# A change to a kernel

A Trainium2 kernel in raw Bass. Each change is traced through the code before it is run; then its result is given, and at the end why.

## The inputs

From the reference program:

~~~python
kernel_name = 'mk_adaln_ffn_d2_seqx_r8_3db213'
~~~

The reference program's inputs, by name, type and shape:

~~~text
x: float32 [128, 32, 256]
itok_B_0_7: int32 [128]
fside_8xS_0: float32 [8, 32]
itok_B_0_6: int32 [128]
L0_cond_weights: float32 [8, 32, 32]
L0_ffn_gate_w: float32 [8, 256]
L0_ffn_w1: float32 [8, 176, 256]
L0_ffn_w2: float32 [8, 256, 176]
L0_ffn_w3: float32 [8, 176, 256]
L0_ffn_sw1: float32 [352, 256]
L0_ffn_sw2: float32 [256, 352]
L0_ffn_sw3: float32 [352, 256]
L1_cond_W: float32 [256, 256]
L1_cond_A: float32 [8, 16, 256]
L1_cond_Bm: float32 [8, 256, 16]
L1_cond_scalings: float32 [8]
L1_ffn_w_gating: float32 [2, 256, 1024]
L1_ffn_w_linear: float32 [1024, 256]
~~~

## The kernel

This version passes the check below. Parts that the changes do not touch are left out, as marked.

~~~python
from contextlib import ExitStack
import numpy as np
import concourse.bass as bass
from concourse import mybir
F32 = mybir.dt.float32
F32R = mybir.dt.float32r
BF16 = mybir.dt.bfloat16
F16 = mybir.dt.float16
F8 = mybir.dt.float8e4
I32 = mybir.dt.int32
ALU = mybir.AluOpType
ACT = mybir.ActivationFunctionType
AX = mybir.AxisListType
P = 128
BATCH, CH, D = 128, 32, 256
TOK = BATCH * CH
TILES = TOK // P
GT = 4
GTOK = GT * P
GROUPS = TILES // GT
BPT = P // CH
E, INNER = 8, 176
SHARED = 2 * INNER
REST = INNER - P
LO_AT = 64
# ... lines 26 to 29 left out
KC = D // P
HID = 1024
HC = HID // P
SLOT_TILES = 2 * TILES + E
PAIRS = SLOT_TILES // 2
USED_TILES = 2 * TILES + E - 1
WORDS = SLOT_TILES // 8
W_STEPS = PAIRS // 2 - 2
# ... lines 38 to 43 left out
FIRST_LANES = 36
POOL_PLACES = 28
SPREAD = 2
GATHERS = 3
# ... lines 48 to 55 left out
def tiles_of(i):
    return min(2, USED_TILES - 2 * i)
def adaln_ffn(nc, front_in, pick_in, adapters, consts, table, x, gate, sw13, sw2, rw13, rw2, l1w, scal, wgate, wlin, out, kept, slots_out):
# ... lines 59 to 63 left out
    with ctx:
        base = [(nc.sbuf_base + 63) // 64 * 64]
        def at(name, shape, dt, place=None):
            place = base if place is None else place
            size = int(np.prod(shape[1:])) * mybir.dt.size(dt)
            t = nc.alloc_sbuf_tensor_at(name, shape, dt, offset=place[0])
            place[0] += (size + 63) // 64 * 64
            return t
# ... lines 72 to 81 left out
        tword = at("tword", [1, WORDS], I32)
# ... lines 83 to 86 left out
        prod = at("prod", [P, GT, CH, E], F32, early)
        early[0] = base[0] + 4 * KC * SHARED * 4
        front = at("front", [P, TILES + E], I32, early)
        pick = at("pick", [E, BATCH + CH + 2], I32, early)
        hot_out = at("hot_out", [E, BATCH], F32, early)
        xtr_last = at("xtr_last", [P, GT, D], F32, early)
        bias = at("bias", [P, TILES], F32, early)
        gatew = at("gatew", [P, KC, E], F32, early)
        gate4 = at("gate4", [P, KC, HALF, COLS], F32, early)
        lraw = at("lraw", [P, 2, P], F32, early)
        scl = at("scl", [P, 1], F32, early)
        spare = at("spare", [P, 1], F32, early)
        idi = at("idi", [P, BATCH], I32, early)
        w13h = at("w13h", [P, E, KC * SHARED], F32R)
        assert early[0] <= base[0], (early[0], base[0])
        w13l = at("w13l", [P, E, KC * SHARED], F32R)
        swst = at("swst", [P, KC * 2 * SHARED], F32, [base[0]])
        sw2st = at("sw2st", [P, 3 * D], F32, [base[0] + 8 * KC * SHARED])
        w2h = at("w2h", [P, E, 2 * D], F32R)
        w2l = at("w2l", [P, E, 2 * D], F32R)
        after_routed = base[0]
        w13raw = at("w13raw", [P, E, KC * SHARED], F32, [after_routed - 8 * 2 * D * E - 4 * KC * SHARED * E])
        w2raw = at("w2raw", [P, E, 2 * D], F32, [after_routed - 4 * 2 * D * E])
        xt_at = base[0]
        xtT = at("xtT", [P, GROUPS - 1, KC, GTOK], F32)
        pf = [xt_at]
        places = at("places", [P, ENTRIES, SLOT_TILES], F16, pf)
        lanes_rest = at("lanes_rest", [P, ENTRIES - FIRST_LANES, P], F16, pf)
        assert pf[0] <= xt_at + 16 * KC * GTOK, pf
        xtL = at("xtL", [P, GROUPS - 2, KC, GTOK], F32R, [xt_at])
        rings_at = base[0]
        hidden_at = rings_at + 4 * GT * D
        top_at = (nc.sbuf_usable_end - 8 * (KC * 2 * SHARED + 3 * D)) // 64 * 64
        top = [top_at]
        sw13h = at("sw13h", [P, KC, 2 * SHARED], F32R, top)
        sw13l = at("sw13l", [P, KC, 2 * SHARED], F32R, top)
        sw2h = at("sw2h", [SC, 3, D], F32R, top)
        sw2l = at("sw2l", [SC, 3, D], F32R, top)
        pr = [xt_at]
# ... lines 126 to 135 stand in the diff
        silr = at("silr", [P, 2, INNER], F32, pr)
        hr = at("hr", [P, 3, P], F32, pr)
        hrh = at("hrh", [P, 2, 2, P], F32R, pr)
        hrl = at("hrl", [P, 2, P], F32R, pr)
        assert pr[0] <= rings_at + 40 * GTOK, (pr[0], rings_at)
        pr = [rings_at + 40 * GTOK]
        yr = at("yr", [P, 2, 2 * D], F32, pr)
        after_rings = pr[0]
        pc = [after_rings]
        l1h = at("l1h", [P, 4, D], F32R, pc)
        l1l = at("l1l", [P, 4, D], F32R, pc)
        wg8 = at("wg8", [P, KC, 2, HID], F8, pc)
        wl8 = at("wl8", [P, HC, D], F8, pc)
        px = [pc[0]]
        xtL_last = at("xtL_last", [P, KC, GTOK], F32R, [px[0]])
        xtT_last = at("xtT_last", [P, KC, GTOK], F32, px)
        xsh = at("xsh", [P, 2, KC, GTOK], F32R, px)
        assert px[0] <= top_at, (px[0], top_at)
        xtr = at("xtr", [P, GROUPS - 1, GT, D], F32, [rings_at])
        routing_at = rings_at + 4 * (GROUPS - 1) * GT * D
        def xtr_of(g):
            return xtr[:, g] if g < GROUPS - 1 else xtr_last[:, :, :]
        def xT_of(g):
            return xtT[:, g] if g < GROUPS - 1 else xtT_last[:, :, :]
        def x_hi_of(i):
            return xsh[:, i % 2 if i <= EARLY else 0]
        def x_lo_of(i):
            return xtL[:, i] if i < EARLY else xsh[:, 1] if i == EARLY else xtL_last[:, :, :]
        def hidden(name, place):
            return (at("sil" + name, [SC, 2, GTOK], F32, place), at("hsf" + name, [SC, 2, GTOK], F32, place),
                    at("hsh" + name, [SC, 3, GTOK], F32R, place), at("hsl" + name, [SC, 3, GTOK], F32R, place))
        ps_ = [hidden_at]
        hidden_s = hidden("", ps_)
        assert ps_[0] <= routing_at, (ps_[0], routing_at)
        pl = [rings_at]
        hidden_late = hidden("_late", pl)
        assert pl[0] <= rings_at + 40 * GTOK, (pl[0], rings_at)
        pq = [routing_at]
        lanes_first = at("lanes_first", [P, FIRST_LANES, P], F16, [routing_at])
# ... lines 175 to 192 left out
        onesb = at("onesb", [P, P], BF16, pq)
        ohb = at("ohb", [P, E, TILES], BF16, pq)
        lanei = at("lanei", [P, ENTRIES], I32, pq)
        placei = at("placei", [P, ENTRIES], I32, pq)
        pq = [max(pq[0], routing_at + 2 * P * FIRST_LANES)]
        seq = at("seq", [P, P], F16, pq)
        lanef = at("lanef", [P, ENTRIES], F16, pq)
        placef = at("placef", [P, ENTRIES], F32, pq)
        placeh = at("placeh", [P, ENTRIES], F16, pq)
        assert pq[0] <= pc[0], (pq[0], pc[0])
        te1 = at("te1", [1, SLOT_TILES, E], F32, te_at)
        te2 = at("te2", [1, SLOT_TILES], F32, te_at)
        te3 = at("te3", [1, SLOT_TILES], F32, te_at)
        words = at("words", [1, WORDS], F32, te_at)
        q = [after_routed - 8 * (KC * SHARED * E + 2 * D * E)]
        ga = at("ga", [P, 2, GT, D], F32, q)
        gb = at("gb", [P, 2, GT, D], F32, q)
        xm = at("xm", [P, 2, GT, D], F32, q)
        xmh = at("xmh", [P, KC, GTOK], F32R, q)
        xml = at("xml", [P, KC, GTOK], F32R, q)
        xaf = at("xaf", [P, GTOK], F32, q)
        xah = at("xah", [P, GTOK], F32R, q)
        xal = at("xal", [P, GTOK], F32R, q)
        h8 = at("h8", [P, 2, KC, GTOK], F8, q)
        gel = at("gel", [P, 2, GTOK], BF16, q)
        ff1 = at("ff1", [P, 2, GTOK], BF16, q)
        actb = at("actb", [P, 4, GTOK], BF16, q)
        act8 = at("act8", [P, HC, GTOK], F8, q)
        ob = at("ob", [P, GT, D], BF16, q)
        fin = at("fin", [P, 2, GT, D], F32, q)
        assert q[0] <= after_routed
        bank = [psum(f"bank{i}", [P, 512]) for i in range(8)]
        S = {}
        def s(name):
            if name not in S:
                S[name] = sem(name)
            return S[name]
        for name in ("ids_in front_in pick_in table_in const_in shapes_in gate_in sw_in hot_ready rows_ready c_link c_prep out_ready bias_made bias_ready "
                     "cond_done xt_ready T_done xtT_ready gate_spread raw_done raw_kept logit_psum "
# ... lines 232 to 238 stand in the diff
            s(name)
        x_first = [sem(f"x_first{h}") for h in range(2)]
        x_in = [sem(f"x_in{g}") for g in range(GROUPS)]
        rw_in = [sem(f"rw_in{e}") for e in range(E)]
        kept_early = [sem(f"kept_early{g}") for g in range(GROUPS - 2)]
        kept_late = sem("kept_late")
        xg_in = [sem(f"xg_in{k}") for k in range(GATHERS)]
        y_out = [sem(f"y_out{k}") for k in range(2)]
        st_in = [sem(f"st_in{k}") for k in range(2)]
        first_in = [sem(f"first_in{j}") for j in range(GT)]
        yg_in = [sem(f"yg_in{k}") for k in range(2)]
        o_out = [sem(f"o_out{k}") for k in range(2)]
        ident = cst[:, C_ID:C_ID + P]
        def picks(t0, t1):
            shape = [P, t1 - t0, CH, E]
            return (tabr[:, :, :].unsqueeze(1).broadcast_to(shape),
                    hot[:, t0:t1, :].unsqueeze(2).broadcast_to(shape))
        block = ctx.enter_context(nc.Block())
        @block.sync
        def _(sp):
            sp.dma_start(tabr[:, :, :].rearrange("p j e -> p (j e)"), table).then_inc(s("table_in"), 16)
            sp.dma_start(xres[:, 0:2, :], x_t[0][:, 0:2, :]).then_inc(x_first[0], 16)
            sp.dma_start(cst[:, 0:C_BLK], consts[:, 0:C_BLK]).then_inc(s("shapes_in"), 16)
            def load_x(g):
                sp.dma_start(xres[:, g * GT:(g + 1) * GT, :], x_t[g]).then_inc(x_in[g], 16)
            def load_expert(e):
                for raw, src in ((w13raw, rw13), (w2raw, rw2)):
                    sp.dma_start(raw[:, e, :], src[:, e, :]).then_inc(rw_in[e], 16)
            def keep(g):
                sp.wait_ge(s("xt_ready"), g * GT + GT)
                sp.dma_start(kept_t[g], xtr_of(g)).then_inc(kept_early[g] if g < GROUPS - 2 else kept_late, 16)
            for g in range(1, 5):
                load_x(g)
            sp.dma_start(swst[:, :], sw13).then_inc(s("sw_in"), 16)
            sp.dma_start(sw2st[:, :], sw2).then_inc(s("sw_in"), 16)
            for g in range(5, GROUPS):
                load_x(g)
            sp.dma_start(cst[:, C_BLK:C_COLS], consts[:, C_BLK:C_COLS]).then_inc(s("const_in"), 16)
            sp.dma_start(idi[:, :], adapters.partition_broadcast(P)).then_inc(s("ids_in"), 16)
# ... lines 278 to 297 left out
            for i in range(PAIRS):
                if i % 2 == 0 and i // 2 < W_STEPS:
                    load_step(i // 2)
                sp.wait_ge(s("y_kept"), i + 1)
                n = tiles_of(i)
                sp.dma_start(slots_out_t[:, 2 * i:2 * i + n, :], yr[:, i % 2].rearrange("p (j f) -> p j f", j=2)[:, 0:n]).then_inc(y_out[i % 2], 16)
            for k in range(2):
                sp.wait_ge(y_out[k], 16 * PAIRS // 2)
# ... lines 306 to 313 left out
            for n, (j0, j1, _) in enumerate(LAST):
                if n == 1:
                    continue
                sp.wait_ge(s("last_ready"), n + 1)
                sp.dma_start(out_t[GROUPS - 1][:, j0:j1, :], fin[:, 1, j0:j1, :]).then_inc(o_out[1], 16)
            sp.wait_ge(o_out[0], 16 * (GROUPS // 2 + 1))
            sp.wait_ge(o_out[1], 16 * (GROUPS // 2 - 1 + len(LAST)))
        @block.gpsimd
        def _(pool):
            pool.memset(onesb[:, :], 1.0).then_inc(s("c_prep"), 1)
            pool.memset(segm[:, :, :], 1.0).then_inc(s("c_prep"), 1)
            pool.wait_ge(s("c_prep"), 2)
            pool.memset(segm[:, :, 0:1], 0.0).then_inc(s("c_prep"), 1)
            pool.memset(gate4[:, :, :, :], 0.0).then_inc(s("gate_spread"), 1)
            pool.wait_ge(s("pick_in"), 16)
            pool.tensor_scalar(hot_out[:, :], pick[:, 0:BATCH], pick[:, BATCH + CH:BATCH + CH + 1].bitcast(F32),
                              pick[:, BATCH + CH + 1:].bitcast(F32), ALU.is_equal, ALU.mult).then_inc(s("out_ready"), 1)
            pool.wait_ge(s("gate_in"), 32)
            pool.wait_ge(s("gate_spread"), 1)
            for m in range(HALF):
                pool.tensor_copy(gate4[:, :, m, m * E:(m + 1) * E], gatew[:, :, :]).then_inc(s("gate_spread"), 1)
            pool.wait_ge(s("sw_in"), 32)
            for k in range(KC):
                pool.tensor_copy(sw13h[:, k, :], swst[:, k * 2 * SHARED:(k + 1) * 2 * SHARED]).then_inc(s("sw_hi"), 1)
            def shared_x_hi(i):
                pool.wait_ge(s("xtT_ready"), i * 2 + 2)
                pool.tensor_copy(x_hi_of(i).rearrange("p a b -> p (a b)"), xT_of(i)[:, :, :].rearrange("p a b -> p (a b)")
                                 ).then_inc(s("xs_hi"), 1)
            shared_x_hi(0)
            pool.tensor_copy(sw2h[:, :, :].rearrange("p a b -> p (a b)"), sw2st[0:SC, :]).then_inc(s("sw_hi"), 1)
            shared_x_hi(1)
            pool.wait_ge(s("r_digits"), 1)
            for c in range(POOL_PLACES):
                t = c % TILES
                if c % 28 == 0:
                    pool.wait_ge(s("u_done"), (c // 28 + 1) * 3)
                pool.tensor_scalar(places[:, c, :], cst[:, C_J:C_J + SLOT_TILES], placef[:, c:c + 1],
                                   cst[:, C_TOKEN + t:C_TOKEN + t + 1], ALU.is_equal, ALU.mult).then_inc(s("r_places"), 1)
            pool.wait_ge(s("r_perm"), 1)
# ... lines 353 to 365 stand in the diff
                    pool.indirect_dma_start(out=buf[:, g % 2, j, :], out_offset=None, in_=slots_out,
                                            in_offset=bass.IndirectOffsetOnAxis(slot[:, k, g * GT + j:g * GT + j + 1], 0)
                                            ).then_inc(yg_in[g % 2] if g else first_in[j], 16)
            def gather(g):
                pool.wait_ge(s("comb_done"), (g - 1) * GT)
                for j in range(GT):
                    pool.wait_ge(s("gate_done"), (g - 2) * HC + 2 * j + 1)
                    gather_tile(g, j)
            def final(g):
                for h in range(2 if g < GROUPS - 2 else 1):
                    pool.wait_ge(s("ob_ready"), g * 2 + h + 1)
                    if h == 0 and g >= 2:
                        pool.wait_ge(o_out[g % 2], 16 * (g // 2))
                    pool.tensor_tensor(fin[:, g % 2, 2 * h:2 * h + 2, :].rearrange("p a b -> p (a b)"),
                                       xm[:, g % 2, 2 * h:2 * h + 2, :].rearrange("p a b -> p (a b)"),
                                       ob[:, 2 * h:2 * h + 2, :].rearrange("p a b -> p (a b)"), ALU.add
                                       ).then_inc(s("fin_ready"), 1)
            gather_tile(0, 0)
            pool.wait_ge(s("u_done"), EARLY * 3 + 2)
            gather_tile(0, 1)
            pool.wait_ge(s("u_done"), EARLY * 3 + 3)
            gather_tile(0, 2)
            pool.wait_ge(s("z_done"), EARLY * 2 + 1)
            gather_tile(0, 3)
            for j in range(GT - 1):
                pool.wait_ge(s("u_done"), EARLY * 3 + 4 + j)
                gather_tile(1, j)
            pool.wait_ge(s("xm_T"), 1)
            gather_tile(1, 3)
            for g in range(GROUPS):
                if g >= 1:
                    final(g - 1)
                if g + 2 < GROUPS:
                    gather(g + 2)
        @block.scalar
        def _(act):
            act.dma_start(front[:, :], front_in).then_inc(s("front_in"), 16)
            act.dma_start(pick[:, :], pick_in).then_inc(s("pick_in"), 16)
            act.dma_start(xres[:, 2:GT, :], x_t[0][:, 2:GT, :]).then_inc(x_first[1], 16)
# ... lines 405 to 413 left out
            def shared_x_hi(i):
# ... lines 415 to 418 left out
                act.activation(x_hi_of(i).rearrange("p a b -> p (a b)"), xT_of(i)[:, :, :].rearrange("p a b -> p (a b)"),
                               ACT.Copy).then_inc(s("xs_hi"), 1)
            def keep_xT(i):
                for c in range(KC):
                    act.wait_ge(s("T_done"), i * KC + c + 1)
                    act.activation(xT_of(i)[:, c, :], bank[6 + c][:, :], ACT.Copy).then_inc(s("xtT_ready"), 1)
            def keep_raw(h):
                act.wait_ge(s("raw_done"), h + 1)
                act.activation(lraw[:, h, :], bank[4 + h][:, 0:P], ACT.Copy).then_inc(s("raw_kept"), 1)
            act.wait_ge(s("bias_made"), 1)
            act.activation(bias[:, :], bank[5][:, 0:TILES], ACT.Copy).then_inc(s("bias_ready"), 1)
# ... lines 430 to 441 left out
            def shared_h_hi(i, c, buffers=hidden_s, first=False):
# ... lines 443 to 447 left out
                act.activation(hsh[0:rows, c, :], hsf[0:rows, b, :], ACT.Copy).then_inc(s("hh_ready"), 1)
# ... lines 449 to 456 left out
            def routed_weight_hi(i):
                act.wait_ge(rw_in[i], 32)
                act.activation(w13h[:, i, :], w13raw[:, i, :], ACT.Copy)
                act.activation(w2h[:, i, :], w2raw[:, i, :], ACT.Copy).then_inc(s("rw_hi"), 1)
# ... lines 461 to 481 left out
            shared_x_hi(2)
            routed_weight_hi(2)
            act.wait_ge(kept_late, 16 * 2)
            def token_places(c0, c1):
                for c in range(c0, c1):
                    t = c % TILES
                    act.wait_ge(s("r_equal"), c - POOL_PLACES + 1)
                    act.activation(places[:, c, :], places[:, c, :], ACT.Copy, scale=cst[:, C_TOKEN + t:C_TOKEN + t + 1]
                                   ).then_inc(s("r_scaled"), 1)
            shared_act(1)
            shared_x_hi(3)
            routed_weight_hi(3)
            routed_weight_hi(4)
            shared_act(2)
            shared_x_hi(4)
            for e in range(5, E):
                routed_weight_hi(e)
            shared_act(3)
            shared_x_hi(5)
            token_places(28, 36)
            shared_act(4, between=((36, 44), (44, 54), (54, ENTRIES)))
            shared_x_hi(6)
            shared_act(5)
            def routed_x_hi(i, k):
                act.wait_ge(s("xr_T"), i + 1)
                n = tiles_of(i) * KC * P
                act.activation(xgh[:, k, 0:n], bank[3 - k][:, 0:n], ACT.Copy).then_inc(s("xr_hi"), 1)
            def routed_silu(i):
                for j in range(tiles_of(i)):
                    act.wait_ge(s("up_done"), 2 * i + j + 1)
                    act.activation(silr[:, j, :], bank[j][:, 0:INNER], ACT.Silu).then_inc(s("silr_ready"), 1)
            def routed_h_hi(i):
                act.wait_ge(s("hr_T"), i + 1)
                n = tiles_of(i)
                act.activation(hrh[:, 0:n, 0, :], bank[4][:, 0:n * P].rearrange("p (a b) -> p a b", a=n), ACT.Copy
                               ).then_inc(s("hr_hi"), 1)
                act.activation(hrh[:, 0:n, 1, :], bank[7][:, 0:P].unsqueeze(1).broadcast_to([P, n, P]), ACT.Copy
                               ).then_inc(s("hr_hi"), 1)
            def routed_y(i, k, first=False):
# ... lines 521 to 528 stand in the diff
            def routed(i, k, first=False):
                routed_h_hi(i - 1)
                routed_x_hi(i + 1, k)
                routed_silu(i)
                routed_y(i - 1, k, first)
            def second_hi(q):
                act.wait_ge(s("l1_in"), 16)
                act.activation(l1h[:, q, :], l1st[:, q, :], ACT.Copy).then_inc(s("l1_hi"), 1)
            for i in range(1, PAIRS - 1):
                routed(i, (i + 1) % 2, i <= 2)
                if 4 <= i < 4 + L1_PARTS:
                    second_hi(i - 4)
            routed_h_hi(PAIRS - 2)
            routed_silu(PAIRS - 1)
            routed_y(PAIRS - 2, 0)
            routed_h_hi(PAIRS - 1)
            routed_y(PAIRS - 1, 1)
            shared_act(EARLY, hidden_late)
            shared_x_hi(EARLY + 1)
            shared_act(EARLY + 1, hidden_late)
            def x_hi(g, first=False):
                act.wait_ge(s("xm_T"), g + 1)
                if not first:
                    act.wait_ge(s("H_done"), g * 2)
                for c in range(KC):
                    act.activation(xmh[:, c, :], bank[4 + c][:, :], ACT.Copy).then_inc(s("xm_hi"), 1)
            def xa_hi(g):
                act.wait_ge(s("xa_m"), g + 1)
                act.activation(xah[:, :], xaf[:, :], ACT.Copy).then_inc(s("xa_hi"), 1)
            def gelu(g, c, first=False):
                b = c % 2
                act.wait_ge(s("gate_done"), g * HC + c + 1)
                if not first or c >= 2:
                    act.wait_ge(s("act_ready"), g * HC + c - 1)
                act.activation(gel[:, b, :], bank[b][:, :], ACT.Gelu_apprx_tanh).then_inc(s("gel_ready"), 1)
                act.wait_ge(s("up2_done"), g * HC + c + 1)
                act.activation(ff1[:, b, :], bank[2 + b][:, :], ACT.Copy).then_inc(s("ff1_ready"), 1)
            def down_out(g, h, first=False):
                act.wait_ge(s("down_done"), g * 2 + h + 1)
                if not first:
                    act.wait_ge(s("fin_ready"), g * 2 - 1 + h)
                act.activation(ob[:, 2 * h:2 * h + 2, :].rearrange("p a b -> p (a b)"), bank[6 + h][:, :],
                               ACT.Copy).then_inc(s("ob_ready"), 1)
            def last_out():
                g = GROUPS - 1
                down_out(g - 1, 1)
                for n, (j0, j1, b) in enumerate(LAST):
# ... lines 576 to 580 left out
                    act.activation(ob[:, j0:j1, :].rearrange("p a b -> p (a b)"),
                                   bank[b][:, 0:(j1 - j0) * D], ACT.Copy).then_inc(s("ob_ready"), 1)
# ... lines 583 to 604 left out
        def _(dve):
# ... lines 606 to 626 left out
            def shared_x_lo(i):
# ... lines 628 to 630 left out
                elif i <= 1:
# ... lines 632 to 683 left out
            def add_shared(i, halves=range(2)):
                for h in halves:
                    dve.wait_ge(s("z_done"), i * 2 + h + 1)
                    rows = xres[:, bass.ds(i * GT + 2 * h, 2), :].rearrange("p a b -> p (a b)")
                    dve.tensor_tensor(rows, rows, bank[6 + h][:, :], ALU.add).then_inc(s("z_added"), 1)
            def routed_weight_lo(i):
                dve.wait_ge(s("rw_hi"), i + 1)
                for raw, hi, lo in ((w13raw, w13h, w13l), (w2raw, w2h, w2l)):
                    ins = dve.tensor_tensor(lo[:, i, :], raw[:, i, :], hi[:, i, :].bitcast(F32), ALU.subtract)
                ins.then_inc(s("rw_split"), 1)
# ... lines 694 to 765 left out
            def one_hot_lanes(c0, c1):
                dst = lanes_first[:, c0:c1, :] if c1 <= FIRST_LANES else lanes_rest[:, c0 - FIRST_LANES:c1 - FIRST_LANES, :]
                dve.tensor_tensor(dst, seq[:, :].unsqueeze(1).broadcast_to([P, c1 - c0, P]),
# ... lines 769 to 796 left out
            dve.tensor_copy(tword[:, :], words[:, :]).then_inc(s("r_expert"), 1)
            dve.tensor_copy(placeh[:, :], placei[:, :])
            dve.wait_ge(s("r_expert"), 1)
# ... lines 800 to 841 left out
            hidden_lo(5, 2)
            routed_weight_lo(7)
            def routed_x_lo(i, k):
                dve.wait_ge(s("xr_hi"), i + 1)
                n = tiles_of(i) * KC * P
                dve.tensor_tensor(xgl[:, k, 0:n], bank[3 - k][:, 0:n], xgh[:, k, 0:n].bitcast(F32),
                                  ALU.subtract).then_inc(s("xr_split"), 1)
            def routed_mul(i):
                for j in range(tiles_of(i)):
                    dve.wait_ge(s("silr_ready"), 2 * i + j + 1)
                    dve.tensor_tensor(hr[:, j, :], silr[:, j, 0:P], bank[j][:, INNER:INNER + P], ALU.mult)
                    dve.tensor_tensor(hr[:, 2, j * LO_AT:j * LO_AT + REST], silr[:, j, P:INNER], bank[j][:, INNER + P:2 * INNER],
                                      ALU.mult).then_inc(s("hr_ready"), 1)
            def routed_h_lo(i):
                dve.wait_ge(s("hr_hi"), 2 * i + 1)
                n = tiles_of(i)
                dve.tensor_tensor(hrl[:, 0:n, :], bank[4][:, 0:n * P].rearrange("p (a b) -> p a b", a=n),
                                  hrh[:, 0:n, 0, :].bitcast(F32), ALU.subtract).then_inc(s("hr_split"), 1)
                dve.wait_ge(s("hr_hi"), 2 * i + 2)
                spare = slice(LO_AT, LO_AT + REST)
                for j, own, other in ((0, slice(0, REST), spare), (1, spare, slice(0, REST)))[0:n]:
                    ins = dve.tensor_tensor(hrh[other, j, 1, :], bank[7][own, 0:P], hrh[own, j, 1, :].bitcast(F32), ALU.subtract)
                ins.then_inc(s("hr_split"), 1)
            dve.wait_ge(s("hs_split"), EARLY * 3)
            routed_x_lo(0, 0)
            add_shared(EARLY - 1)
            routed_x_lo(1, 1)
            link(dve.tensor_scalar(hr[:, 2, :], ident[:, 0:P], 0.0, None, ALU.mult))
            routed_mul(0)
            shared_x_lo(EARLY)
            def cast_step(p):
                dve.wait_ge(st_in[p % 2], 32 * (p // 2 + 1))
                at_g, at_l = p * WG_COLS, p * WL_COLS
                dve.tensor_scalar(wg8[:, :, :, :].rearrange("p a b c -> p (a b c)")[:, at_g:at_g + WG_COLS],
                                  wgst[:, p % 2, :], FP8_MAX, -FP8_MAX, ALU.min, ALU.max, saturate=False)
                dve.tensor_scalar(wl8[:, :, :].rearrange("p a b -> p (a b)")[:, at_l:at_l + WL_COLS],
                                  wlst[:, p % 2, :], FP8_MAX, -FP8_MAX, ALU.min, ALU.max, saturate=False
                                  ).then_inc(s("w_cast"), 1)
            def second_lo(q):
                dve.wait_ge(s("l1_hi"), q + 1)
                dve.tensor_tensor(l1l[:, q, :], l1st[:, q, :], l1h[:, q, :].bitcast(F32), ALU.subtract
                                  ).then_inc(s("l1_ready"), 1)
            for i in range(1, PAIRS - 1):
                routed_h_lo(i - 1)
                routed_x_lo(i + 1, (i + 1) % 2)
                routed_mul(i)
                if i % 2 == 0 and 2 <= i < 2 + 2 * W_STEPS:
                    cast_step((i - 2) // 2)
                if i % 2 == 1 and 5 <= i < 5 + 2 * L1_PARTS:
                    second_lo((i - 5) // 2)
            routed_h_lo(PAIRS - 2)
            routed_mul(PAIRS - 1)
            routed_h_lo(PAIRS - 1)
            shared_mul(EARLY, buffers=hidden_late)
            shared_x_lo(EARLY + 1)
            add_shared(EARLY)
            def combine_a(g, k, j):
                dve.scalar_tensor_tensor(ga[:, k, j, :], ga[:, k, j, :], prob[:, 0, bass.ds(g * GT + j, 1)],
                                         xres[:, bass.ds(g * GT + j, 1), :].rearrange("p a b -> p (a b)"),
                                         ALU.mult, ALU.add).then_inc(s("comb_a"), 1)
            def combine_b(g, k, j):
                dve.wait_ge(s("comb_a"), g * GT + j + 1)
                dve.scalar_tensor_tensor(xm[:, k, j, :], gb[:, k, j, :], prob[:, 1, bass.ds(g * GT + j, 1)],
                                         ga[:, k, j, :], ALU.mult, ALU.add).then_inc(s("comb_done"), 1)
            def gathered(g, k):
                dve.wait_ge(yg_in[k], g * 64 + 64 * k)
            def x_lo(g):
                for c in range(KC):
                    dve.wait_ge(s("xm_hi"), g * KC + c + 1)
                    dve.tensor_tensor(xml[:, c, :], bank[4 + c][:, :], xmh[:, c, :].bitcast(F32),
                                      ALU.subtract).then_inc(s("xm_split"), 1)
            def xa_mask(g):
                nb = GT * BPT
                dve.wait_ge(s("xa_done"), g + 1)
                dve.tensor_tensor(xaf[:, :].rearrange("p (b c) -> p b c", b=nb), bank[4][:, :].rearrange("p (b c) -> p b c", b=nb),
                                  amask[:, bass.ds(g * nb, nb)].unsqueeze(2).broadcast_to([P, nb, CH]),
                                  ALU.mult).then_inc(s("xa_m"), 1)
            def xa_lo(g):
                dve.wait_ge(s("xa_hi"), g + 1)
                dve.tensor_tensor(xal[:, :], xaf[:, :], xah[:, :].bitcast(F32), ALU.subtract).then_inc(s("xa_split"), 1)
            def to_h8(g, k):
                for c in range(KC):
                    dve.wait_ge(s("H_done"), g * KC + c + 1)
                    dve.tensor_scalar(h8[:, k, c, :], bank[5 - c][:, :], FP8_MAX, -FP8_MAX, ALU.min, ALU.max,
                                      saturate=False).then_inc(s("h8_ready"), 1)
            def gated(g, c, first):
                b = c % 2
                dve.wait_ge(s("ff1_ready"), g * HC + c + 1)
# ... lines 930 to 1006 left out
        def _(pe):
            def three(dst, ah, al, bh, bl, first, last):
                pe.matmul(dst, al, bh, start=first, stop=False, skip_group_check=True)
                pe.matmul(dst, ah, bl, start=False, stop=False, skip_group_check=True)
                return pe.matmul(dst, ah, bh, start=False, stop=last, skip_group_check=True)
# ... lines 1012 to 1033 left out
            def router(i):
                h, m = i // HALF, i % HALF
                pe.wait_ge(s("xtT_ready"), i * 2 + 2)
                for c in range(KC):
                    for j in range(GT):
                        ins = pe.matmul(bank[4 + h][j * COLS:(j + 1) * COLS, 0:P], gate4[:, c, m, :],
                                        xT_of(i)[:, c, j * P:(j + 1) * P], start=(m == 0 and c == 0),
                                        stop=(m == HALF - 1 and c == KC - 1), tile_position=(0, j * COLS), skip_group_check=True)
# ... lines 1042 to 1070 left out
            def ranks():
                pe.wait_ge(s("r_ob"), 1)
                pe.matmul(bank[4][:, 0:TILES * E], lowb[:, :], ohb[:, :, :].rearrange("p e t -> p (e t)"),
                          start=True, stop=False, skip_group_check=True)
                pe.wait_ge(s("c_prep"), 3)
                pe.matmul(bank[4][:, 0:TILES * E], onesb[:, :], upto[:, :, :].rearrange("p e t -> p (e t)"),
                          start=False, stop=False, skip_group_check=True)
                pe.matmul(bank[4][:, TILES * E:TILES * E + E], onesb[:, :], upto[:, :, TILES - 1:TILES].rearrange("p e t -> p (e t)"),
                          start=False, stop=True, skip_group_check=True).then_inc(s("r_rank"), 1)
            def listed(c0, c1):
                for c in range(c0, c1):
# ... lines 1082 to 1087 left out
                    ins = pe.matmul(bank[5][:, 0:SLOT_TILES], lane, places[:, c, :],
                                    start=(c == 0), stop=(c == ENTRIES - 1), skip_group_check=True)
                if c1 == ENTRIES:
                    ins.then_inc(s("r_listed"), 1)
            def shared_up(i, first=False, parts=range(6)):
                if parts[0] == 0:
                    pe.wait_ge(s("xs_split"), i + 1)
                for part in parts:
# ... lines 1096 to 1100 left out
                    for k in range(KC):
                        ins = three(bank[2 * factor + c % 2][0:rows, :], sw13h[:, k, col:col + rows],
                                    sw13l[:, k, col:col + rows], x_hi_of(i)[:, k, :], x_lo_of(i)[:, k, :], k == 0, k == KC - 1)
                    ins.then_inc(s("u_done" if factor else "g_done"), 1)
            def shared_down(i, buffers=hidden_s, first=False, chunks=range(3)):
# ... lines 1106 to 1108 left out
                for c in chunks:
                    rows = SCH[c][1]
                    pe.wait_ge(s("hs_split"), i * 3 + c + 1)
                    for j in range(GT):
                        ins = three(bank[6 + j // 2][:, (j % 2) * D:(j % 2 + 1) * D],
# ... lines 1114 to 1135 left out
                shared_down(i, chunks=[2])
            shared_up(EARLY - 2, parts=range(2, 6))
            shared_down(EARLY - 2, chunks=range(2))
            shared_up(EARLY - 1, parts=[0])
            pe.wait_ge(s("m_sub"), 1)
            listed(0, 24)
            shared_up(EARLY - 1, parts=[1])
            listed(24, 44)
            shared_down(EARLY - 2, chunks=[2])
            listed(44, ENTRIES)
            shared_up(EARLY - 1, parts=range(2, 6))
            def routed_T(i, k, first=False):
                pe.wait_ge(xg_in[i % GATHERS], i // GATHERS * 32 + 16 * tiles_of(i))
                if not first:
                    pe.wait_ge(s("xr_split"), i - 1)
                for j in range(tiles_of(i)):
                    for c in range(KC):
                        col = (j * KC + c) * P
                        ins = pe.transpose(bank[3 - k][:, col:col + P], xg[i % GATHERS][:, j, c * P:(c + 1) * P], ident)
                ins.then_inc(s("xr_T"), 1)
            def routed_up(i, k, experts, first=False):
                pe.wait_ge(s("xr_split"), i + 1)
                if not first:
                    pe.wait_ge(s("hr_ready"), 2 * i)
                for j in range(tiles_of(i)):
                    for c in range(KC):
                        x_at = slice((j * KC + c) * P, (j * KC + c + 1) * P)
                        wh, wl = (w[:, bass.ds(experts[j], 1), c * SHARED:(c + 1) * SHARED].rearrange("p a f -> p (a f)")
                                  for w in (w13h, w13l))
                        ins = three(bank[j][:, 0:SHARED], xgh[:, k, x_at], xgl[:, k, x_at], wh, wl, c == 0, c == KC - 1)
                    ins.then_inc(s("up_done"), 1)
            def routed_hT(i, first=False):
                pe.wait_ge(s("hr_ready"), 2 * i + tiles_of(i))
                if not first:
                    pe.wait_ge(s("hr_split"), 2 * i)
                for j in range(tiles_of(i)):
                    pe.transpose(bank[4][:, j * P:(j + 1) * P], hr[:, j, :], ident)
                ins = pe.transpose(bank[7][:, 0:P], hr[:, 2, :], ident)
                ins.then_inc(s("hr_T"), 1)
# ... lines 1175 to 1193 stand in the diff
                one = [(word // E ** m) % E for m in range(8)]
                return [one[m:m + 2] for m in range(0, 8, 2)]
            pe.wait_ge(s("r_expert"), 1)
            experts = experts_of(0)
            shared_down(EARLY - 1, chunks=range(2))
            routed_T(0, 0, True)
            shared_down(EARLY - 1, chunks=[2])
            routed_T(1, 1, True)
            pe.wait_ge(s("rw_split"), E)
            routed_up(0, 0, experts[0], True)
            for n in range(1, PAIRS):
                if n + 1 < PAIRS:
                    routed_T(n + 1, (n + 1) % 2)
                routed_hT(n - 1, n == 1)
# ... lines 1208 to 1214 stand in the diff
            def mid_T(g, k, first=False, tiles=range(GT)):
                if not first:
                    pe.wait_ge(s("comb_done"), (g + 1) * GT)
                    pe.wait_ge(s("h8_ready"), g * KC)
                for j in tiles:
                    if first:
                        pe.wait_ge(s("comb_done"), j + 1)
                    for c in range(KC):
                        ins = pe.transpose(bank[4 + c][:, j * P:(j + 1) * P], xm[:, k, j, c * P:(c + 1) * P], ident)
                if tiles[-1] == GT - 1:
                    ins.then_inc(s("xm_T"), 1)
            def adapters_down(g):
                pe.wait_ge(s("xm_split"), (g + 1) * KC)
                for c in range(KC):
                    ins = three(bank[4][:, :], l1h[:, 2, c * P:(c + 1) * P], l1l[:, 2, c * P:(c + 1) * P],
                                xmh[:, c, :], xml[:, c, :], c == 0, c == KC - 1)
                ins.then_inc(s("xa_done"), 1)
            def linear(g, o):
                if o == 1:
                    pe.wait_ge(s("xa_m"), g + 1)
                o_at = slice(o * P, (o + 1) * P)
                for c in range(KC):
                    three(bank[5 - o][:, :], l1h[:, c, o_at], l1l[:, c, o_at], xmh[:, c, :], xml[:, c, :], c == 0, False)
            def adapters_up(g):
                pe.wait_ge(s("xa_split"), g + 1)
                for o in range(KC):
                    o_at = slice(o * P, (o + 1) * P)
                    three(bank[5 - o][:, :], l1h[:, 3, o_at], l1l[:, 3, o_at], xah[:, :], xal[:, :], False, True
                          ).then_inc(s("H_done"), 1)
            def ffn_up(g, k, c, first):
                b = c % 2
                if c == 0:
                    pe.wait_ge(s("h8_ready"), (g + 1) * KC)
                if c >= 2 or not first:
                    pe.wait_ge(s("ff1_ready"), g * HC + c - 1)
                for half, bk, done in ((0, b, "gate_done"), (1, 2 + b, "up2_done")):
                    for kk in range(KC):
                        ins = pe.matmul(bank[bk][:, :], wg8[:, kk, half, c * P:(c + 1) * P], h8[:, k, kk, :],
                                        start=(kk == 0), stop=(kk == KC - 1))
                    ins.then_inc(s(done), 1)
            def ffn_down(g, half, first, chunks=range(HC)):
                if chunks[0] == 0:
                    if not first:
                        pe.wait_ge(s("ob_ready"), g * 2)
                    elif half == 0:
                        pe.wait_ge(s("z_added"), 2 * GROUPS)
                pe.wait_ge(s("act8_ready"), g * HC + (chunks[-1] + 1 if half == 0 else HC))
                for c in chunks:
                    for j in range(2 * half, 2 * half + 2):
                        ins = pe.matmul(bank[6 + half][:, (j % 2) * D:(j % 2 + 1) * D], act8[:, c, j * P:(j + 1) * P],
                                        wl8[:, c, :], start=(c == 0 and j % 2 == 0), stop=(c == HC - 1),
                                        skip_group_check=True)
                if chunks[-1] == HC - 1:
                    ins.then_inc(s("down_done"), 1)
                elif len(chunks) == 1:
                    ins.then_inc(s("act8_used"), 1)
            shared_up(EARLY, parts=range(1, 6))
            pe.wait_ge(s("y_kept"), PAIRS)
# ... lines 1273 to 1283 left out
            def last_down():
                g = GROUPS - 1
                pe.wait_ge(s("ob_ready"), g * 2 - 1)
                def product(c, j, b, at):
                    return pe.matmul(bank[b][:, at * D:(at + 1) * D], act8[:, c, j * P:(j + 1) * P], wl8[:, c, :],
                                     start=(c == 0 and at == 0), stop=(c == HC - 1), skip_group_check=True)
# ... lines 1290 to 1342 left out
def kernel(x, itok_B_0_7, fside_8xS_0, itok_B_0_6, L0_cond_weights, L0_ffn_gate_w, L0_ffn_w1, L0_ffn_w2, L0_ffn_w3,
# ... lines 1344 to 1353 left out
    for at in (0, LO_AT):
        rw2[at:at + REST, :, 1] = L0_ffn_w2.transpose(2, 0, 1)[P:]
# ... lines 1356 to 1360 left out
    ins = {
        "front": np.concatenate([np.repeat(itok_B_0_7, CH).reshape(TILES, P).T,
                                 shapes.view(np.int32)], 1),
        "pick": np.concatenate([np.tile(subjects.transpose(1, 0, 2).reshape(1, BATCH), (E, 1)),
                                np.concatenate([fside_8xS_0.reshape(E, CH), np.arange(E, dtype=f)[:, None], np.ones((E, 1), f)],
                                               1).view(np.int32)], 1),
# ... lines 1367 to 1392 left out
~~~

## The check

Each version is built for the chip and then run in the instruction-level simulator with its race detector on. The run must end, and the outputs must be finite and agree with the reference within bounds. A version can fail by a data race, a semaphore race, a deadlock, NaN or inf, wrong values, a read of memory that it has not written, or a refusal by the build. The simulator fills memory that was never written with NaN and refuses most reads of bytes that still belong to an earlier tile.

## Change 1, to the kernel above

~~~diff
--- before.py
+++ after.py
@@ -126,10 +126,11 @@
         l1st = at("l1st", [P, 4, D], F32, pr)
         wgst = at("wgst", [P, 2, WG_COLS], F32, pr)
         wlst = at("wlst", [P, 2, WL_COLS], F32, pr)
-        px = [xt_at + 16 * KC * GTOK - 4096]
+        px = [xt_at + 16 * KC * GTOK - 6144]
         assert pr[0] <= px[0], (pr[0], px[0])
         xg = [at(f"xg{k}", [P, 2, D], F32, px) for k in range(GATHERS)]
-        assert px[0] <= xt_at + 18 * KC * GTOK, px
+        restl = at("restl", [P, GATHERS, D], F32R, px)
+        assert px[0] <= xt_at + 20 * KC * GTOK, px
         pr = [rings_at]
         xgh = at("xgh", [P, 2, 2 * KC * P], F32R, pr)
         xgl = at("xgl", [P, 2, 2 * KC * P], F32R, pr)
@@ -232,7 +233,7 @@
                      "m_sub m_exp r_ob r_rank r_digits r_lanes r_places r_listed r_perm r_expert sw_hi sw_split "
                      "r_equal r_scaled xs_hi xs_split g_done u_done sil_ready h_ready hh_ready hs_split z_done z_added "
                      "rw_hi rw_split "
-                     "xr_T xr_hi xr_split up_done silr_ready hr_ready hr_T hr_hi hr_split y_done y_kept "
+                     "xr_T xr_hi xr_split up_done silr_ready hr_ready hr_T hr_hi hr_split y_done y_kept rest_laid "
                      "l1_in l1_hi w_cast l1_ready y_stored "
                      "comb_a comb_done xm_T xm_hi xm_split xa_done xa_m xa_hi xa_split H_done h8_ready "
                      "gate_done up2_done gel_ready ff1_ready act_ready act8_ready down_done act8_used ob_ready fin_ready half_ready last_ready").split():
@@ -353,13 +354,29 @@
             for g in range(GROUPS - 2):
                 pool.wait_ge(kept_early[g], 16)
             pool.wait_ge(kept_late, 16 * 2)
+            def lay_rest(i):
+                if i >= GATHERS:
+                    pool.wait_ge(s("y_done"), i - GATHERS + 1)
+                at = 2 * i + 1
+                word = pool.value_load(tword[0:1, at // 8:at // 8 + 1], min_val=0, max_val=E ** 8 - 1)
+                expert = (word // E ** (at % 8)) % E
+                pool.tensor_copy(restl[LO_AT:LO_AT + REST, i % GATHERS, :],
+                                 w2l[LO_AT:LO_AT + REST, bass.ds(expert, 1), D:2 * D].rearrange("p a f -> p (a f)")
+                                 ).then_inc(s("rest_laid"), 1)
             for i in range(PAIRS):
+                if i == GATHERS:
+                    pool.wait_ge(s("r_expert"), 1)
+                    pool.wait_ge(s("rw_split"), E)
                 if i >= GATHERS:
+                    lay_rest(i - GATHERS)
                     pool.wait_ge(s("xr_T"), i - GATHERS + 1)
                 for j in range(tiles_of(i)):
                     pool.indirect_dma_start(out=xg[i % GATHERS][:, j, :], out_offset=None, in_=kept,
                                             in_offset=bass.IndirectOffsetOnAxis(perm[:, 2 * i + j:2 * i + j + 1], 0)
                                             ).then_inc(xg_in[i % GATHERS], 16)
+            for i in range(PAIRS - GATHERS, PAIRS):
+                if tiles_of(i) == 2:
+                    lay_rest(i)
             pool.wait_ge(s("y_stored"), 1)
             def gather_tile(g, j):
                 for k, buf in enumerate((ga, gb)):
@@ -521,8 +538,9 @@
                 act.wait_ge(s("y_done"), i + 1)
                 if not first:
                     act.wait_ge(y_out[k], i * 8 - 8 * k)
-                n = tiles_of(i) * D
-                act.activation(yr[:, k, 0:n], bank[5 + k][:, 0:n], ACT.Copy).then_inc(s("y_kept"), 1)
+                for j in range(tiles_of(i)):
+                    ins = act.activation(yr[:, k, j * D:(j + 1) * D], bank[5 + j][:, 0:D], ACT.Copy)
+                ins.then_inc(s("y_kept"), 1)
             routed_x_hi(0, 0)
             routed_x_hi(1, 1)
             routed_silu(0)
@@ -1175,19 +1193,23 @@
             def routed_down(i, k, experts, first=False):
                 pe.wait_ge(s("hr_split"), 2 * i + 1)
                 if not first:
-                    pe.wait_ge(s("y_kept"), i - 1)
-                elif i == 1:
+                    pe.wait_ge(s("y_kept"), i)
+                else:
                     pe.wait_ge(s("z_added"), 2 * EARLY)
                 for j in range(tiles_of(i)):
                     wh, wl = (w[:, bass.ds(experts[j], 1), 0:D].rearrange("p a f -> p (a f)") for w in (w2h, w2l))
-                    three(bank[5 + k][:, j * D:(j + 1) * D], hrh[:, j, 0, :], hrl[:, j, :], wh, wl, j == 0, False)
+                    three(bank[5 + j][:, 0:D], hrh[:, j, 0, :], hrl[:, j, :], wh, wl, True, False)
                 pe.wait_ge(s("hr_split"), 2 * i + 2)
                 for j in range(tiles_of(i)):
-                    dst = bank[5 + k][:, j * D:(j + 1) * D]
                     both = w2h[0:LO_AT + REST, bass.ds(experts[j], 1), D:2 * D].rearrange("p a f -> p (a f)")
-                    rest = w2l[0:LO_AT + REST, bass.ds(experts[j], 1), D:2 * D].rearrange("p a f -> p (a f)")
-                    pe.matmul(dst, hrh[0:LO_AT + REST, j, 1, :], rest, start=False, stop=False, skip_group_check=True)
-                    ins = pe.matmul(dst, hrh[0:LO_AT + REST, j, 1, :], both, start=False, stop=True, skip_group_check=True)
+                    pe.matmul(bank[5 + j][:, 0:D], hrh[0:LO_AT + REST, j, 1, :], both, start=False, stop=False,
+                              skip_group_check=True)
+                rest = w2l[0:REST, bass.ds(experts[0], 1), D:2 * D].rearrange("p a f -> p (a f)")
+                ins = pe.matmul(bank[5][:, 0:D], hrh[0:REST, 0, 1, :], rest, start=False, stop=True, skip_group_check=True)
+                if tiles_of(i) == 2:
+                    pe.wait_ge(s("rest_laid"), i + 1)
+                    ins = pe.matmul(bank[6][:, 0:D], hrh[LO_AT:LO_AT + REST, 1, 1, :], restl[LO_AT:LO_AT + REST, i % GATHERS, :],
+                                    start=False, stop=True, skip_group_check=True)
                 ins.then_inc(s("y_done"), 1)
             def experts_of(q):
                 word = pe.value_load(tword[0:1, q:q + 1], min_val=0, max_val=E ** 8 - 1)
@@ -1208,7 +1230,7 @@
                 routed_up(n, n % 2, experts[n])
                 if n % 4 == 3 and n + 1 < PAIRS:
                     experts += experts_of((n + 1) // 4)
-                routed_down(n - 1, (n - 1) % 2, experts[n - 1], n <= 2)
+                routed_down(n - 1, (n - 1) % 2, experts[n - 1], n == 1)
             routed_hT(PAIRS - 1)
             shared_up(EARLY, parts=[0])
             routed_down(PAIRS - 1, 1, experts[PAIRS - 1])
~~~

### Trace

1. Hunks in order.
- Layout: `px` starts 2048 B lower, the three `xg` buffers follow, then new `restl` [P, 3, 256] F32R; the assert moves to `20 * KC * GTOK`.
- Names: semaphore `rest_laid` added.
- Pool: `lay_rest(i)` waits on `y_done`, loads a word of `tword`, copies rows 64..111 of `w2l` to `restl`. It is called in the gather loop and after it.
- ScalarE: `routed_y` reads bank 5+j, one copy per tile.
- TensorE: `routed_down` moves from bank 5+k to bank 5+j, waits `y_kept >= i`, waits `z_added` at the first pair, and splits the w2l product into two 48-row matmuls.
- Loop: `first` is now true only for n == 1.

2. Space. GTOK = 512, KC = 2, so `16 * KC * GTOK` = 16384. `px` starts at xt_at+10240. Each `xg` is 2048 B, so they end at 16384. `restl` is 3*256*4 = 3072 B, ending at 19456, and the assert bound is 20480. The lower assert is `pr[0] <= px[0]`: `l1st` is 4096 B. The lines defining WG_COLS and WL_COLS are left out. W_STEPS = 36//2-2 = 16 steps covering `wg8` (4096 columns) and `wl8` (2048) give 256 and 128, hence 2048 B and 1024 B. The total of 7168 stays below 10240.

3. Do the moved `xg` bytes still have an earlier reader? Bytes 10240..16383 were `xtL`/`xtT` groups 2 and 3 and part of `lanes_rest`. The first gather follows `pool.wait_ge(s("r_perm"), 1)`. The permutation comes from bank 5, whose last product `listed(44, ENTRIES)` is the last reader of `lanes_rest` on TensorE, after the shared products of those groups. The lines between `r_listed` and `r_perm` are left out, but the names form that chain and the old place overlapped `lanes_rest` too. Closed as far as printed.

4. `restl` covers 16384..19455, which is group 4 of `xtT` and `xtL`. `shared_up` of group 4 reads `x_lo_of(4)`. Pool first writes `restl` after `pool.wait_ge(s("rw_split"), E)`. VectorE issues `hidden_lo(5, 2)` before `routed_weight_lo(7)`. The hidden values of group 5 require TensorE's up products of group 5, which come after those of group 4, and matmuls complete in program order. Group 6, used later, sits at 24576 and above. The rings begin at 28672. No overlap remains.

5. Are the copied bytes right? For pair i, tile 1 is slot 2i+1. Pair 0 has at = 1, word 0, digit 1. Pair 17 has at = 35, word 4, digit 3. Pair 34 has at = 69, word 8, digit 5; WORDS = 9. TensorE takes `(word // E ** m) % E` with the same digits. `tword` is written before `r_expert` rises, and Pool waits for it. `w2l` rows 64..111 of the second half are the low parts of `rw2[at:at+REST, :, 1]` at LO_AT = 64, written by VectorE before `rw_split` 8. The copy is SBUF to SBUF on Pool, with the same partitions on both sides, so no core reads another's rows. F32R values are already rounded.

6. Slot reuse. `lay_rest(3)` overwrites slot 0 after `y_done >= 1`, which `routed_down(0)` posts on its `restl` matmul, the last reader. For i = 17 the wait is 15, so pair 14 is finished, and 14 % 3 = 17 % 3. For i = 34 the wait is 32, pair 31. Closed by the wait `i - GATHERS + 1`.

7. Count of `rest_laid`. Loop trips 3..35 lay pairs 0..32; the tail lays 33 and 34. Pair 35 has `tiles_of` = min(2, 71-70) = 1 and is skipped both by the tail and by TensorE. The wait `i + 1` for pair 34 is 35, exactly the total. Pool is the only producer.

8. Can Pool and TensorE wait in a circle? TensorE reaches `routed_down(m)` after `routed_T(m+2)`. That needs gather m+2, whose waits are `xr_T >= m` and lay_rest(m-1). lay_rest(m) comes next on Pool, before the wait of gather m+3, and needs only `y_done >= m-2`. At m = 0, lay_rest(0) needs `rw_split` 8, which `routed_up(0)` needs too, and gathers 0..2 are already issued. At m = 33 and 34 the tail follows gather 35, which waits `xr_T >= 33`; TensorE posts that well before `routed_down(33)`. No cycle.

9. Can the tighter `y_kept >= i` lock? In trip n, `routed_down(n-1)` needs `routed_y(n-2)`. ScalarE does that in its `routed(n-1)`, after x_hi(n), which needs `routed_T(n)` of trip n-1, and silu(n-1), from up(n-1) of the same trip. All are earlier on TensorE. `y_out` there needs the store of pair n-4, older still. The last, down(35), needs y(34), which ScalarE runs before `routed_h_hi(35)`. Only overlap is lost.

10. Banks. ScalarE reads bank 5 then bank 6 and increments on the last copy; its queue is strict FIFO. TensorE writes either bank for the next pair only after `y_kept >= i`, so no engine pair meets there. For pair 0, bank 6 was last read by `add_shared(5)`; `2 * EARLY` covers it, and VectorE issues that before `routed_mul(0)`, so there is no lock. Bank 7 takes only the transpose.

11. Accumulation. Each tile now owns its bank, and its first product starts the group, clearing only that bank. The rest only add.

12. Row tiles. The 48-row matmul at partition 0 goes to bank 5, the one at partition 64 to bank 6. The Trainium skill's PSUM page warns that different row tiles must not write the same bank at once. Here the two small ones use different banks. The 112-row product before them shares rows with each, so it occupies their array rows. Both operands start at partition 64, a legal row position.

13. Value. For tile 0, rows 0..47 of `hrh` hold the high part and 64..111 the low; tile 1 is reversed. `both` still gives (hi+lo)*wh. The new rest is hi*wl from rows 0..47 for tile 0 and rows 64..111 for tile 1. Only lo*wl is dropped, the term `three` drops everywhere.

14. Pool's reads of `w2l` against the later writes into that region: `y_stored` follows all 36 pairs, and pair 34 follows lay_rest(34). Ordered. Thirty-five `value_load` calls on Pool might strain registers; TensorE already carries nine words and 72 indices, and the Trainium skill does not state a register limit, so this stays a residual risk.

15. No fault found. The riskiest access is the Pool write of `restl` over group 4 and over its own slots, closed by `pool.wait_ge(s("rw_split"), E)` and the `y_done` wait. The forecast is a pass, with a small doubt on registers and the builder's treatment of a 48-row float32r product at partition 64.

Verdict before the run: it passes the check (chance of passing: 79 in 100).

### Result

The version failed with a data race.

~~~text
RaceCondition: Serialization hazard (Pool instruction with Q7 core 4 reading SBUF partitions 64-79 then Pool instruction with Q7 core 0 reading SBUF partitions 64-79): the earlier instruction completes at semaphore $214 >= 32 and engine Pool has only waited for $214 >= 0 when the current instruction issues; two Q7 cores both reading, or both writing, the same 16 SBUF partitions at the same time can corrupt data and hang the Pool engine (seen on trn2 hardware). Make the Pool engine wait for the earlier instruction's completion before it issues the current one.
Earlier instruction:
I-428 :  PL DMACopy out=[dt.float32@xg0_90_set+256:[[512, 128], [1, 256]]] in=[dt.float32@kept_set:[[256, 4096], [1, 256]], dt.int32@perm_53_set+1:[[72, 128], [1, 1]], R[Pool_last_index_426]] queue=qPoolDynamic mode=Copy oob_is_err=True cce_op=AluOpType.bypass single_packet=False ant_dge_precooked=False  update:S[xg_in0]+=16
Current instruction:
I-452 :  PL TensorCopy out=[dt.float32r@restl_93_set+49152:[[768, 48], [1, 256]]] in=[dt.float32r@w2l_76_set:R[Pool_tmp_463][[4096, 48], [1, 256]]]  update:S[rest_laid]++1
~~~

## Trying a fix

The message pairs I-428, the gather of pair 0 tile 1 (`xg0` at +256, `perm` column 1), with the first `lay_rest` copy, I-452. The gather completes at $214 >= 32, and Pool has waited only for $214 >= 0. The gather's Q7 core 4 reads partitions 64-79. In a Pool compute instruction the cores count from the operand's start partition, so `w2l[LO_AT:LO_AT + REST` makes core 0 read those same partitions. The gather is still unfinished, since `lay_rest` never waits on `xg_in`. The new copy line, starting at 64, set this off. A repair can align the cores or wait for every outstanding gather. Starting both operands at partition 0 aligns them for all 35 copies, including the tail, without new waits.

~~~diff
--- before.py
+++ after.py
@@ -361,6 +361,6 @@
                 word = pool.value_load(tword[0:1, at // 8:at // 8 + 1], min_val=0, max_val=E ** 8 - 1)
                 expert = (word // E ** (at % 8)) % E
-                pool.tensor_copy(restl[LO_AT:LO_AT + REST, i % GATHERS, :],
-                                 w2l[LO_AT:LO_AT + REST, bass.ds(expert, 1), D:2 * D].rearrange("p a f -> p (a f)")
+                pool.tensor_copy(restl[0:LO_AT + REST, i % GATHERS, :],
+                                 w2l[0:LO_AT + REST, bass.ds(expert, 1), D:2 * D].rearrange("p a f -> p (a f)")
                                  ).then_inc(s("rest_laid"), 1)
             for i in range(PAIRS):
~~~

With 112 partitions from 0, core 4 serves 64-79 in the copy as in the gather, and no two cores meet. `restl` already reserves its bytes on every partition, and `routed_weight_lo` writes all of `w2l`, so space, counts and waits stay. The extra rows are covered by `rw_split` and are never read from `restl`. The remaining risk is a fault hidden so far: the 48-row product at partition 64, Pool registers, or the reuse of group 4's bytes. Chance of passing: 80 in 100.

The patched version passed the check.

The patched version passed, and the printed code bears the repair out: it cures the fault by matching the cores, with no added wait. Rows 0-63 are now copied too and nothing reads them. No other printed Pool compute operand starts off partition 0. The patched version was not run on a chip. "The gather is still unfinished" claims too much: no Pool wait covers it, so it may be.

## Why change 1 failed

The rule comes from the check's message: two Q7 cores must not both read, or both write, the same 16 SBUF partitions at the same time. Before the change, every printed Pool compute operand started at partition 0, so core k covered the same rows in it as in a gather, and no wait between them was needed. A chip could be harmed: the message reports corrupted data and a hung Pool engine on trn2 hardware.

The trace in hindsight. Step 5 went wrong. It said "with the same partitions on both sides, so no core reads another's rows". That compared the copy's input with its own output only. It never compared the copy with the gathers issued before it on Pool.

The slice with `LO_AT` = 64 beside `perm[:, 2 * i + j:2 * i + j + 1]` showed the mismatch. In the loop, `lay_rest(i - GATHERS)` also stands ahead of the `xr_T` wait. The Trainium skill's GPSIMD page warns that consecutive Pool instructions are no barrier between cores, though its case is a read after another core's write.

Steps 6 to 8 tested slots, counts and cycles, but not the completion of the gathers. Their numbers hold on recount, and the patched version keeps them: 35 copies, with no circular wait. Step 14 named registers as the residual risk and missed this one. Step 15's "No fault found" fell with step 5. Its doubt about the 48-row product at partition 64 did not come true: the patched version keeps that product and passed.

To carry over. When a Pool compute instruction is added beside other Pool instructions, indirect DMAs among them, map the Q7 cores of each compute operand from its start partition. Then either start the operands so that each core covers the same partitions in both, or look for a Pool wait or an explicit drain that covers the completion of every earlier Pool instruction that reads those partitions (for a read) or writes them (for a write) through other cores.
